# A change to a kernel

A Trainium2 kernel in raw Bass. Each change is traced through the code before it is run; then its result is given, and at the end why.

## The inputs

From the reference program:

~~~python
kernel_name = 'mk_gnn_resnorm_d4_gnn_r8_f93c7e'
~~~

The reference program's inputs, by name, type and shape:

~~~text
x: float32 [6250, 128]
src: int32 [106250]
dst: int32 [106250]
edge_type_40: int32 [106250]
L0_gnn_rFeatures: float32 [40, 128]
L0_gnn_relation_weights: float32 [40, 128, 128]
L0_gnn_loop_weight: float32 [128, 128]
L1_gnn_W: float32 [128, 256]
L1_gnn_att_src: float32 [4, 64]
L1_gnn_att_dst: float32 [4, 64]
L1_gnn_bias: float32 [256]
L1_gnn_fc_w: float32 [256, 128]
L1_gnn_fc_b: float32 [128]
L2_gnn_W_proj: float32 [128, 128]
L2_gnn_score_src: float32 [1, 4, 32]
L2_gnn_score_tgt: float32 [1, 4, 32]
L2_gnn_W_skip: float32 [128, 128]
L2_gnn_bias: float32 [128]
~~~

## The kernel

This version passes the check below. Parts that the changes do not touch are left out, as marked.

~~~python
import concourse.bass as bass
from concourse import mybir
from contextlib import ExitStack
fp32 = mybir.dt.float32
bf16 = mybir.dt.bfloat16
i32 = mybir.dt.int32
u8 = mybir.dt.uint8
ALU = mybir.AluOpType
ACT = mybir.ActivationFunctionType
AX = mybir.AxisListType
DVE_ENGINE = [mybir.EngineType.DVE]
PE_ENGINE = [mybir.EngineType.PE]
P = 128
D = 128
# ... lines 15 to 17 left out
HEADS = 4
F1 = 64
F2 = 32
CAPS, CD = 8, 16
ROUTINGS = 6
NT = -(-N // P)
NTP = NT + 1
# ... lines 25 to 40 left out
BIG = 1e30
def sweep(eng, stages, tiles=None, count=NQ, straight=False):
# ... lines 43 to 48 left out
    first, last = 2, (count - 4) // RING
    for k in range(-4, first * RING):
        peeled(k)
    def turn(i):
        if tiles is not None:
            tiles.load(i * RING + tiles.offset, RING)
        for s in range(RING):
            for off, fn in stages:
                fn(i * RING + (s + off), (s + off) % RING)
# ... lines 58 to 65 left out
def gnn_resnorm_kernel(nc, x_in, src_in, dst_in, type_in, rfeat, relw, loopw,
# ... lines 67 to 69 left out
    with ctx:
        def sb(name, shape, dt, where=ctx):
            return where.enter_context(nc.sbuf_tensor(name, shape, dt))
        def sem(name, where=None):
            if where is None:
                return ctx.enter_context(nc.semaphore(name))
            where.sems.append(nc.alloc_semaphore(name))
            return where.sems[-1]
# ... lines 78 to 87 left out
        ps = ctx.enter_context(nc.psum_tensor("ps", [P, 8, 512], fp32))
        y_tab = nc.dram_tensor("y_tab", [NP * R, D], fp32, kind="Internal").ap()
        t1_tab = nc.dram_tensor("t1_tab", [NP, HEADS * F1 + HEADS + SPLIT_W], fp32, kind="Internal").ap()
        t2_tab = nc.dram_tensor("t2_tab", [NP, HEADS * F2 + HEADS], fp32, kind="Internal").ap()
# ... lines 92 to 97 left out
        x_sb = sb("x_sb", [P, NTP, D], fp32)
        ident = sb("ident", [P, P], fp32)
# ... lines 100 to 107 left out
        early = ctx.enter_context(ExitStack())
        y_row = sb("y_row", [P, NCH], i32, early)
        dl_f = sb("dl_f", [P, NCH], fp32, early)
        with Phase() as ph:
# ... lines 112 to 202 left out
                    def link(ins):
                        n[0] += 1
                        ins.then_inc(s_v, 1)
                        dve.wait_ge(s_v, n[0])
# ... lines 207 to 401 left out
            UN = 4
            GROUPS = NTP * GRP // UN
# ... lines 404 to 437 left out
                def _(pool):
                    for j in range(EJ):
                        nc.gpsimd.indirect_dma_start(
                            out=rec_tab, out_offset=bass.IndirectOffsetOnAxis(ap=row_i[:, j:j + 1], axis=0),
                            in_=pay[:, j, :], in_offset=None).then_inc(s_sc, 16)
                    pool.wait_ge(s_sc, 16 * EJ)
# ... lines 444 to 466 left out
        with Phase() as ph:
# ... lines 468 to 475 left out
            with nc.Block() as block:
                @block.sync
                def _(sp):
                    sp.dma_start(rec[:], rec_tab[0:SLOTS, :].rearrange("(p c) w -> p c w", p=P)).then_inc(s_r, 16)
                    sp.wait_ge(s_d, BL)
                    for b in range(BL):
                        rows = min(P, NCH - b * P)
                        sp.dma_start(dl_tab[b * P:b * P + rows, :], dl_t[0:rows, b, :]).then_inc(s_o, 16)
                    sp.wait_ge(s_o, 16 * BL)
                @block.vector
                def _(dve):
# ... lines 487 to 491 left out
                    for b in range(BL):
                        rows = min(P, NCH - b * P)
                        dve.wait_ge(s_t, b + 1)
                        v.tensor_copy(dl_t[0:rows, b, :], ps[0:rows, b, 0:P]).then_inc(s_d, 1)
                    dve.wait_ge(s_c, 3)
                @block.tensor
                def _(pe):
                    pe.wait_ge(s_c, 1)
                    for b in range(BL):
                        rows = min(P, NCH - b * P)
                        nc.tensor.transpose(ps[0:rows, b, 0:P], dl_f[:, b * P:b * P + rows], ident[:])\
                          .then_inc(s_t, 1)
# ... lines 504 to 546 left out
                q, c = at
                return self.sets[q // RING][q % RING * CQ + c]
        def keep_warm(bank, n):
            for _ in range(n):
                nc.tensor.matmul(ps[:, bank, :], ident_b[:], ident_b[:].unsqueeze(1).broadcast_to([P, 4, P]),
                                 start=True, stop=True)
        def hot_quad(q, out_ap, op=ALU.is_equal):
# ... lines 554 to 625 stand in the diff
            var = sb(f"var_{name}", [P, NTP], fp32, ph)
            std = sb(f"std_{name}", [P, NTP], fp32, ph)
            s_cen = sem(f"centred_{name}", ph)
            s_sq = sem(f"squared_{name}", ph)
            s_var = sem(f"variances_{name}", ph)
            s_std = sem(f"deviations_{name}", ph)
            def dve_part(dve, link):
                v = nc.vector
                link(v.tensor_reduce(mean[:], x_sb[:], AX.X, ALU.add))
                link(v.tensor_scalar(mean[:], mean[:], 1.0 / D, None, ALU.mult))
                v.tensor_tensor(x_sb[:], x_sb[:], mean[:].unsqueeze(2).broadcast_to([P, NTP, D]),
                                ALU.subtract).then_inc(s_cen, 1)
                dve.wait_ge(s_sq, 1)
                link(v.tensor_reduce(var[:], sq[:], AX.X, ALU.add))
                v.tensor_scalar(var[:], var[:], 1.0 / D, 1e-5, ALU.mult, ALU.add).then_inc(s_var, 1)
                dve.wait_ge(s_std, 1)
                link(v.reciprocal(std[:], std[:]))
                link(v.tensor_tensor(x_sb[:], x_sb[:], std[:].unsqueeze(2).broadcast_to([P, NTP, D]), ALU.mult))
            def act_part(act):
                act.wait_ge(s_cen, 1)
                nc.scalar.activation(sq[:], x_sb[:], ACT.Square).then_inc(s_sq, 1)
                act.wait_ge(s_var, 1)
                nc.scalar.activation(std[:], var[:], ACT.Sqrt).then_inc(s_std, 1)
            return dve_part, act_part
        def linker(dve, s, base=0):
            count = [0]
            def link(ins):
                count[0] += 1
                ins.then_inc(s, 1)
                dve.wait_ge(s, base + count[0])
            return link
        acc0 = ctx.enter_context(ExitStack())
        acc = sb("acc", [P, NTP, HEADS * F1 + HEADS], fp32, acc0)
        with Phase() as ph:
            W = D + 1
# ... lines 661 to 672 left out
            with nc.Block() as block:
                @block.sync
                def _(sp):
                    def targets(q, s):
                        if not isinstance(q, int) or q >= RING:
                            sp.wait_ge(s_byt, (q - RING) * 2 + 1)
                        sp.dma_start(dl_b[:, s, :], dl_tab.rearrange("(q c) e -> q (c e)", c=CQ)[bass.ds(q, 1), :]
                                     .broadcast_to([P, CQ * P])).then_inc(s_dl[s], 16)
                    def keep_bytes(q, s):
# ... lines 682 to 684 left out
                        sp.dma_start(hb_tab[:, bass.ds(q * CQ, CQ), :], bytes_0[:, s]).then_inc(s_bst[s], 16)
# ... lines 686 to 689 left out
                def _(pool):
                    pool.wait_ge(s_ini, 2)
                    gather = gather_quads(pool, y_tab, y_row, ring, s_gath, s_sum, D)
                    sweep(pool, [(0, gather)], straight=True)
                @block.vector
                def _(dve):
                    nc.vector.memset(acc[:], 0.0).then_inc(s_ini, 1)
# ... lines 697 to 710 left out
                    tiles = TilesAhead(DVE_ENGINE)
# ... lines 712 to 721 left out
                    sweep(dve, [(1, hot), (0, add), (0, hot_bytes),
                                (0, tiles.ahead)], straight=True)
                @block.tensor
                def _(pe):
                    def total(q, s):
                        pe.wait_ge(s_hot, q + 1)
                        pe.wait_ge(s_gath[s], gathered(q, s))
                        if not isinstance(q, int) or q >= 2:
                            pe.wait_ge(s_acc, (q - 1) * CQ)
                        for c in range(CQ):
                            last = nc.tensor.matmul(ps[:, (s % 2) * CQ + c, 0:W], hots[:, s, c, :], ring[:, s, c, :],
# ... lines 733 to 782 stand in the diff
            link(v.tensor_tensor(rest, exact, parts(0), ALU.subtract))
# ... lines 784 to 864 stand in the diff
            HP = 3 * HEADS
            with Phase() as ph:
                ring = sb(f"ring_{name}", [P, RING, CQ, RW], fp32, ph)
                others = sb(f"others_{name}", [P, RING, CQ, P], bf16, ph)
                parts = sb(f"slot_parts_{name}", [P, RING, CQ * HP], bf16, ph)
                lines = sb(f"lines_{name}", [CQ * HP, RING, P], bf16, ph)
                place_no = sb(f"place_no_{name}", [CQ * HP, CQ * HEADS], fp32, ph)
# ... lines 872 to 878 left out
                s_l = sem(f"arithmetic_{name}", ph)
# ... lines 880 to 888 left out
                def turned(s):
                    return ps[0:CQ * HP, 4 + s % 2, 0:P // 2].bitcast(bf16)
# ... lines 891 to 1014 left out
                def _(act):
                    act.wait_ge(s_m, 1)
                    nc.scalar.activation(own[:], own[:], ACT.Exp).then_inc(s_g, 1)
        def attend_pairs(name, f, t_tab, keep_tab, exp_n, own):
            hf = HEADS * f
            W = hf + HEADS
# ... lines 1021 to 1023 left out
            OC = 2 * OP
# ... lines 1025 to 1141 left out
                        def add(g, a):
                            dve.wait_ge(s_sum, g * OP + a + 1)
                            if g or a:
                                dve.wait_ge(s_acc, g * OP + a)
                            t = acc[:, bass.ds(tiles[g % 4 * OP + a], 1), 0:W].rearrange("p t w -> p (t w)")
                            v.tensor_tensor(t, ps[:, a, 0:W], t, ALU.add).then_inc(s_acc, 1)
# ... lines 1148 to 1228 left out
        def attend_batches(name, f, t_tab, a_dst, last_neg, top_neg):
            hf = HEADS * f
            W = hf + HEADS
            HW = 3 * HEADS
            BC = 16
            NB = NCH // BC
            ZR, HR, WR, NR = 3, 3, 2, 4
            GROUPS = ((0, 3), (3, 6), (6, 9), (9, 12), (12, 14), (14, 16))
            NG = len(GROUPS)
            with Phase() as ph:
# ... lines 1239 to 1284 left out
                with nc.Block() as block:
                    @block.sync
                    def _(sp):
                        for b in range(NB):
                            if b >= HR:
                                sp.wait_ge(s_hot, b - HR + 1)
                            sp.dma_start(hb[:, b % HR], hb_tab[:, b * BC:(b + 1) * BC, :]).then_inc(s_hb[b % HR], 16)
# ... lines 1292 to 1383 left out
                    def _(act):
# ... lines 1385 to 1389 left out
                        def shift(b):
# ... lines 1391 to 1398 left out
                            nc.scalar.activation(msg[:, b % WR, :, hf:W], low[:, b % WR], ACT.Exp,
                                                 bias=neg[:, s:s + 1]).then_inc(s_e, 1)
# ... lines 1401 to 1412 left out
                    def _(pe):
                        tiles = TilesAhead(PE_ENGINE)
                        pe.wait_ge(s_ini, 1)
                        def expand(b):
# ... lines 1417 to 1420 left out
                            for c in range(BC):
                                at = b * BC + c
                                last = nc.tensor.matmul(
# ... lines 1424 to 1426 left out
                            last.then_inc(s_exp, 1)
                        def lanes(b):
                            pe.wait_ge(s_lt, b + 1)
                            nc.tensor.transpose(lane_row(b), lane_top[:, b % NR, :], ident[:]).then_inc(s_row, 1)
                        def spread_top(b):
                            pe.wait_ge(s_rt, b + 1)
                            nc.tensor.matmul(spread(b), one_row[:], run_top[0:1, b % NR:b % NR + 1], start=True, stop=True)\
                              .then_inc(s_bc, 1)
                        def totals(b):
                            pe.wait_ge(s_hot, b + 1)
                            for n, (c0, c1) in enumerate(GROUPS):
# ... lines 1438 to 1443 left out
                                for c in range(c0, c1):
                                    last = nc.tensor.matmul(sums(c), hots[:, b % WR, c, :], msg[:, b % WR, c, :],
                                                            start=True, stop=True)
                                last.then_inc(s_sum, 1)
                        for b in range(-2, NB):
# ... lines 1449 to 1453 left out
                            if b + 2 < NB:
                                expand(b + 2)
                                if b + 3 < NB:
                                    tiles.load(b + 3)
        with Phase() as l1:
            a_src = sb("a_src1", [P, NTP, HEADS], fp32, l1)
            a_dst = sb("a_dst1", [P, NTP, HEADS], fp32, l1)
            most = sb("most1", [P, NTP, HEADS], fp32, l1)
# ... lines 1462 to 1517 stand in the diff
                s_l = sem(f"arithmetic_{name}", ph)
                with nc.Block() as block:
                    @block.vector
                    def _(dve):
                        ln_dve(dve, linker(dve, s_l))
# ... lines 1523 to 1557 stand in the diff
                        link(v.tensor_scalar(den[:], den[:], 1e-16, None, ALU.add))
                        link(v.reciprocal(den[:], den[:]))
                        link(v.tensor_tensor(den[:], den[:], rf, ALU.mult))
                        a = acc[:, :, 0:D]
                        link(v.tensor_tensor(a.rearrange("p t (h f) -> p t h f", f=F2),
# ... lines 1563 to 1569 stand in the diff
                        dve.wait_ge(s_ex, 1)
                        link(v.scalar_tensor_tensor(out=x_sb[:], in0=low[:], scalar=-1.0, in1=x_sb[:],
                                                    op0=ALU.add, op1=ALU.add))
                    @block.scalar
                    def _(act):
                        nc.scalar.activation(last_neg[:], last_neg[:], ACT.Exp, bias=top_neg[:, 0:1], scale=-1.0)\
                          .then_inc(s_rf, 1)
                        act.wait_ge(s_low, 1)
                        nc.scalar.activation(low[:], low[:], ACT.Exp).then_inc(s_ex, 1)
        normalize_block("ln2")
        acc0.close()
        early.close()
        with Phase() as l3:
# ... lines 1583 to 1587 left out
            def capsule_norm(dve, link, src, dst, s_from, s_to, base):
# ... lines 1589 to 1591 left out
                nc.vector.nop().then_inc(s_from, 1)
# ... lines 1593 to 1598 left out
            with Phase() as ph:
                s_l = sem("arithmetic_u0", ph)
# ... lines 1601 to 1604 left out
                with nc.Block() as block:
                    @block.vector
                    def _(dve):
                        v = nc.vector
                        link = linker(dve, s_l)
                        capsule_norm(dve, link, x_sb, unit, s_f, s_t, 0)
                        v.nop().then_inc(s_u, 1)
                    @block.scalar
                    def _(act):
                        nc.scalar.activation(u[:], x_sb[:], ACT.Square).then_inc(s_t, 1)
                        act.wait_ge(s_f, 1)
                        nc.scalar.activation(nrm[:], nrm[:], ACT.Sqrt).then_inc(s_t, 1)
                    @block.sync
                    def _(sp):
                        sp.wait_ge(s_u, 1)
                        sp.dma_start(x3_tab.rearrange("(t p) d -> p t d", p=P), unit[:]).then_inc(s_o, 16)
                        sp.wait_ge(s_o, 16)
            def first_round(name):
                OC = 8
                NO = NCH // OC
                ZR, WR = 5, 2
                with Phase() as ph:
                    z = sb(f"z_{name}", [P, ZR, OC, D], fp32, ph)
                    hb = sb(f"hot_bytes_{name}", [P, ZR, OC, 2 * P], u8, ph)
                    wide = sb(f"wide_{name}", [P, WR, OC, P], fp32, ph)
# ... lines 1630 to 1832 left out
            def later_rounds(name, rounds):
                OP = 4
                NO = NPAIR // OP
                OC = 2 * OP
# ... lines 1837 to 2098 left out
                    def _(dve):
                        link = linker(dve, s_l)
                        link(nc.vector.tensor_tensor(x_sb[:], x_sb[:], u[:], ALU.add))
                        ln_dve(dve, link)
                        nc.vector.nop().then_inc(s_x, 1)
                    @block.scalar
                    def _(act):
                        ln_act(act)
                    @block.sync
                    def _(sp):
                        sp.wait_ge(s_x, 1)
                        sp.dma_start(out[0:(NT - 1) * P, :].rearrange("(t p) d -> p t d", p=P),
                                     x_sb[:, 0:NT - 1, :]).then_inc(s_o, 16)
                        sp.dma_start(out[(NT - 1) * P:N, :], x_sb[0:LAST, NT - 1, :]).then_inc(s_o, 16)
                        sp.wait_ge(s_o, 32)
# ... lines 2114 to 2131 left out
~~~

## The check

Each version is built for the chip and then run in the instruction-level simulator with its race detector on. The run must end, and the outputs must be finite and agree with the reference within bounds. A version can fail by a data race, a semaphore race, a deadlock, NaN or inf, wrong values, a read of memory that it has not written, or a refusal by the build. The simulator fills memory that was never written with NaN and refuses most reads of bytes that still belong to an earlier tile. The race detector takes semaphore waits and drains, with what follows from them, as order. Queue order serves between TensorE's matmuls and transposes, except in the row-tile case below; on another engine it does not order a compute instruction's write after an earlier compute instruction's read, whatever the distance. It also counts as data races, when nothing orders them, two engines on one PSUM bank and 32-partition quadrant, reads included; two matmuls from different row tiles of one tiling mode into one bank and quadrant; and two Pool instructions in which different Q7 cores both read or both write the same 16 partitions, the cores being counted from each operand's start partition. A wait on an engine's compute instruction covers its earlier compute instructions. Most reads of SBUF or PSUM bytes last written under another tensor's name are refused, padding included.

## Change 1, to the kernel above

~~~diff
--- before.py
+++ after.py
@@ -554,72 +554,6 @@
             return nc.vector.tensor_tensor(
                 out_ap, lane[:].unsqueeze(1).broadcast_to([P, CQ, P]),
                 dl_f[:, bass.ds(q * CQ, CQ)].unsqueeze(2).broadcast_to([P, CQ, P]), op)
-        def project(name, ph, k, weights, width):
-            xs = sb(f"xs_{name}", [P, 2, k * P], fp32, ph)
-            xt = sb(f"xt_{name}", [P, 2, k * P], fp32, ph)
-            s_xs = sem(f"staged_{name}", ph)
-            s_tp = sem(f"transposed_{name}", ph)
-            s_xt = sem(f"stationary_{name}", ph)
-            s_mm = sem(f"product_{name}", ph)
-            s_ev = sem(f"product_read_{name}", ph)
-            def tiles(eng, body):
-                for t in range(2):
-                    body(t, t, True)
-                with eng.Fori(1, NTP // 2 - 1) as i:
-                    for s in range(2):
-                        body(2 * i + s, s, False)
-                for t in range(NTP - 2, NTP):
-                    body(t, t % 2, False)
-            def act_part(act, tile):
-                def stage(t, s, early):
-                    if not early:
-                        act.wait_ge(s_tp, t - 1)
-                    nc.scalar.activation(xs[:, s], tile(t), ACT.Copy).then_inc(s_xs, 1)
-                tiles(act, stage)
-            def pe_part(pe):
-                def turn(t, s, early):
-                    pe.wait_ge(s_xs, t + 1)
-                    if not early:
-                        pe.wait_ge(s_xt, t - 1)
-                    for b in range(k):
-                        last = nc.tensor.transpose(ps[:, 4 + s, b * P:(b + 1) * P],
-                                                   xs[:, s, b * P:(b + 1) * P], ident[:])
-                    last.then_inc(s_tp, 1)
-                def product(t, s, early):
-                    pe.wait_ge(s_xt, t + 1)
-                    if not early:
-                        pe.wait_ge(s_ev, t - 1)
-                    for b in range(k):
-                        last = nc.tensor.matmul(ps[:, s, 0:width], xt[:, s, b * P:(b + 1) * P],
-                                                weights[:, b, :], start=b == 0, stop=b == k - 1)
-                    last.then_inc(s_mm, 1)
-                def step(t, s, early):
-                    product(t, s, early)
-                    if not isinstance(t, int) or t + 2 < NTP:
-                        turn(t + 2, s, False)
-                turn(0, 0, True)
-                turn(1, 1, True)
-                tiles(pe, step)
-            def dve_part(dve, read, ready=None):
-                def copy(t, s, early):
-                    dve.wait_ge(s_tp, t + 1)
-                    if not early:
-                        dve.wait_ge(s_mm, t - 1)
-                    nc.vector.tensor_copy(xt[:, s], ps[:, 4 + s, 0:k * P]).then_inc(s_xt, 1)
-                def step(t, s, early):
-                    dve.wait_ge(s_mm, t + 1)
-                    if ready is not None and not early:
-                        ready(t, s)
-                    read(t, s).then_inc(s_ev, 1)
-                    if not isinstance(t, int) or t + 2 < NTP:
-                        copy(t + 2, s, False)
-                copy(0, 0, True)
-                copy(1, 1, True)
-                tiles(dve, step)
-                dve.wait_ge(s_ev, NTP)
-            return act_part, pe_part, dve_part
-        def tile_of(big):
-            return lambda t: big[:, bass.ds(t, 1), :].rearrange("p t d -> p (t d)")
         def normalizer(name, ph):
             sq = sb(f"sq_{name}", [P, NTP, D], fp32, ph)
             mean = sb(f"mean_{name}", [P, NTP], fp32, ph)
@@ -733,50 +667,6 @@
                                                     start=True, stop=True)
                         last.then_inc(s_sum, 1)
                     sweep(pe, [(0, total)], straight=True)
-        with Phase() as ph:
-            h0 = sb("h0", [P, NTP, D], fp32, ph)
-            wl = sb("wl", [P, 1, D], fp32, ph)
-            deg = sb("deg", [P, NTP], fp32, ph)
-            s_w = sem("loop_weight_in", ph)
-            s_l = sem("arithmetic_0", ph)
-            s_deg = sem("degrees_0", ph)
-            s_rt = sem("degree_roots_0", ph)
-            s_h = sem("h_ready_0", ph)
-            act_p, pe_p, dve_p = project("l0", ph, 1, wl, D)
-            ln_dve, ln_act = normalizer("l0", ph)
-            with nc.Block() as block:
-                @block.sync
-                def _(sp):
-                    sp.dma_start(wl[:, 0, :], loopw).then_inc(s_w, 16)
-                    sp.wait_ge(s_w, 16)
-                @block.vector
-                def _(dve):
-                    v = nc.vector
-                    link = linker(dve, s_l)
-                    v.tensor_scalar(deg[:], acc[:, :, D], 1.0, None, ALU.max).then_inc(s_deg, 1)
-                    dve.wait_ge(s_rt, 1)
-                    link(v.reciprocal(deg[:], deg[:]))
-                    v.tensor_tensor(h0[:], acc[:, :, 0:D], deg[:].unsqueeze(2).broadcast_to([P, NTP, D]),
-                                    ALU.mult).then_inc(s_h, 1)
-                    dve.wait_ge(s_h, 1)
-                    def read(t, s):
-                        a = acc[:, bass.ds(t, 1), 0:D].rearrange("p t d -> p (t d)")
-                        return v.tensor_tensor(a, ps[:, s, 0:D], tile_of(h0)(t), ALU.add)
-                    dve_p(dve, read)
-                    link(v.scalar_tensor_tensor(out=x_sb[:], in0=acc[:, :, 0:D], scalar=0.0, in1=x_sb[:],
-                                                op0=ALU.max, op1=ALU.add))
-                    ln_dve(dve, link)
-                @block.scalar
-                def _(act):
-                    act.wait_ge(s_deg, 1)
-                    nc.scalar.activation(deg[:], deg[:], ACT.Sqrt).then_inc(s_rt, 1)
-                    act.wait_ge(s_h, 1)
-                    act_p(act, tile_of(h0))
-                    ln_act(act)
-                @block.tensor
-                def _(pe):
-                    pe.wait_ge(s_w, 16)
-                    pe_p(pe)
         def split_bf16(link, exact, parts, rest):
             v = nc.vector
             link(v.tensor_copy(parts(0), exact))
@@ -784,81 +674,304 @@
             link(v.tensor_copy(parts(1), rest))
             link(v.tensor_tensor(rest, rest, parts(1), ALU.subtract))
             link(v.tensor_copy(parts(2), rest))
-        def attention_tables(name, ph, f, w_in, s_in, d_in, skip_in, t_tab, a_src, a_dst, skip, split):
+        PIECES = ((0, 16), (16, 32), (32, NTP))
+        FOURS = [(a, min(a + 4, NTP)) for a in range(0, NTP, 4)]
+        def piece_of(g):
+            return min(g // 4, 2)
+        def dense_layer(name, ph, first, k, f, fc_in, fc_b, h_b, w_in, s_in, d_in, skip_in, skip_b,
+                        t_tab, a_src, a_dst, skip):
             hf = HEADS * f
             wide = hf + 2 * HEADS + (D if skip_in is not None else 0)
-            wts = sb(f"wts_{name}", [P, 1, wide], fp32, ph)
+            NG = len(FOURS)
+            RS = 3
+            turn_a, made_a, turn_b = ((0, 1), (2, 3), (4, 5)) if first else ((0, 1, 2, 3), (4, 5), (6, 7))
+            made_b = (6, 7, 0, 1, 2, 3) if first else (0, 1, 2, 3, 4, 5)
+            feats = acc[:, :, 0:k * D]
+            st_a = sb(f"stationary_a_{name}", [P, 2, k, 4 * P], fp32, ph)
+            st_b = sb(f"stationary_b_{name}", [P, 2, 4 * P], fp32, ph)
+            fc = sb(f"fc_{name}", [P, k, D], fp32, ph)
+            wts = sb(f"wts_{name}", [P, wide], fp32, ph)
             att = sb(f"att_{name}", [P, 2, hf], fp32, ph)
-            prod = sb(f"attw_{name}", [P, 2, hf], fp32, ph)
-            rows = sb(f"rows_{name}", [P, 2, hf + HEADS], fp32, ph)
-            if split:
+            attw = sb(f"attw_{name}", [P, 2, hf], fp32, ph)
+            rows = sb(f"rows_{name}", [P, RS, 4, hf + 2 * HEADS], fp32, ph)
+            sq = sb(f"sq_{name}", [P, NTP, D], fp32, ph)
+            mean = sb(f"mean_{name}", [P, NTP], fp32, ph)
+            var = sb(f"var_{name}", [P, NTP], fp32, ph)
+            std = sb(f"std_{name}", [P, NTP], fp32, ph)
+            den = sb(f"den_{name}", [P, NTP, 1 if first else HEADS], fp32, ph)
+            if first:
                 parts = sb(f"parts_{name}", [P, NTP, 3, HEADS], bf16, ph)
                 rest = sb(f"parts_rest_{name}", [P, NTP, HEADS], fp32, ph)
-            s_w = sem(f"weights_in_{name}", ph)
+            else:
+                fcb_b = sb(f"fcb_b_{name}", [P, D], fp32, ph)
+                h_col = sb(f"h_col_{name}", [P, k], fp32, ph)
+                skip_bb = sb(f"skip_bb_{name}", [P, D], fp32, ph)
+            s_fc = sem(f"first_weights_in_{name}", ph)
+            s_w = sem(f"table_weights_in_{name}", ph)
             s_l = sem(f"arithmetic_{name}", ph)
-            s_wt = sem(f"weights_ready_{name}", ph)
+            s_deg = sem(f"degrees_{name}", ph)
+            s_rt = sem(f"degree_roots_{name}", ph)
+            s_wr = sem(f"first_weights_ready_{name}", ph)
+            s_wt = sem(f"table_weights_ready_{name}", ph)
+            s_h = sem(f"features_ready_{name}", ph)
+            s_ta = sem(f"features_turned_{name}", ph)
+            s_sa = sem(f"features_stationary_{name}", ph)
+            s_ma = sem(f"products_made_{name}", ph)
+            s_c = sem(f"products_added_{name}", ph)
+            s_cen = sem(f"centred_{name}", ph)
+            s_sq = sem(f"squared_{name}", ph)
+            s_var = sem(f"variances_{name}", ph)
+            s_std = sem(f"deviations_{name}", ph)
+            s_nrm = sem(f"normalized_{name}", ph)
+            s_tb = sem(f"x_turned_{name}", ph)
+            s_sb = sem(f"x_stationary_{name}", ph)
+            s_mb = sem(f"rows_made_{name}", ph)
             s_rows = sem(f"rows_ready_{name}", ph)
-            s_all = sem(f"all_tiles_{name}", ph)
-            s_st = [sem(f"rows_stored_even_{name}", ph), sem(f"rows_stored_odd_{name}", ph)]
-            s_as = sem(f"scores_stored_{name}", ph)
-            act_p, pe_p, dve_p = project(name, ph, 1, wts, wide)
-            tab = t_tab.rearrange("(t p) w -> t p w", p=P)
+            s_as = sem(f"scores_copied_{name}", ph)
+            s_all = sem(f"score_parts_ready_{name}", ph)
+            s_ps = sem(f"score_parts_stored_{name}", ph)
+            s_st = [sem(f"rows_stored_{name}_{n}", ph) for n in range(RS)]
+            tab = t_tab.rearrange("(t p) w -> p t w", p=P)
             with nc.Block() as block:
                 @block.sync
                 def _(sp):
-                    sp.dma_start(wts[:, 0, 0:hf], w_in).then_inc(s_w, 16)
+                    sp.dma_start(fc[:], fc_in.rearrange("(k d) n -> d k n", d=P)).then_inc(s_fc, 16)
+                    if not first:
+                        for n in range(k):
+                            sp.dma_start(h_col[:, n:n + 1], h_b[n * P:(n + 1) * P].rearrange("(d o) -> d o", o=1))\
+                              .then_inc(s_fc, 16)
+                        sp.dma_start(fcb_b[:], fc_b.unsqueeze(0).broadcast_to([P, D])).then_inc(s_fc, 16)
+                    sp.dma_start(wts[:, 0:hf], w_in).then_inc(s_w, 16)
                     sp.dma_start(att[:, 0, :], s_in.unsqueeze(0).broadcast_to([P, hf])).then_inc(s_w, 16)
                     sp.dma_start(att[:, 1, :], d_in.unsqueeze(0).broadcast_to([P, hf])).then_inc(s_w, 16)
                     if skip_in is not None:
-                        sp.dma_start(wts[:, 0, hf + 2 * HEADS:wide], skip_in).then_inc(s_w, 16)
-                    with sp.Fori(0, NTP // 2) as i:
-                        for s in range(2):
-                            sp.wait_ge(s_rows, 2 * i + (s + 1))
-                            sp.dma_start(tab[bass.ds(2 * i + s, 1), :, 0:hf + HEADS].rearrange("t p w -> (t p) w"),
-                                         rows[:, s, :]).then_inc(s_st[s], 16)
-                    if split:
+                        sp.dma_start(wts[:, hf + 2 * HEADS:wide], skip_in).then_inc(s_w, 16)
+                        sp.dma_start(skip_bb[:], skip_b.unsqueeze(0).broadcast_to([P, D])).then_inc(s_w, 16)
+                    for g, (a, b) in enumerate(FOURS):
+                        sp.wait_ge(s_rows, b)
+                        sp.dma_start(tab[:, a:b, 0:hf + HEADS], rows[:, g % RS, 0:b - a, 0:hf + HEADS])\
+                          .then_inc(s_st[g % RS], 16)
+                    if first:
                         sp.wait_ge(s_all, 1)
                         sp.dma_start(t_tab[:, hf + HEADS:].rearrange("(t p) w -> p t w", p=P),
-                                     parts[:].rearrange("p t k h -> p t (k h)").bitcast(fp32)).then_inc(s_as, 16)
-                        sp.wait_ge(s_as, 16)
-                    for s in range(2):
-                        sp.wait_ge(s_st[s], 16 * (NTP // 2))
+                                     parts[:].rearrange("p t k h -> p t (k h)").bitcast(fp32)).then_inc(s_ps, 16)
+                        sp.wait_ge(s_ps, 16)
+                    for r in range(RS):
+                        sp.wait_ge(s_st[r], 16 * len(range(r, NG, RS)))
                 @block.vector
                 def _(dve):
                     v = nc.vector
                     link = linker(dve, s_l)
-                    dve.wait_ge(s_w, 48 if skip_in is None else 64)
-                    link(v.tensor_tensor(prod[:], att[:], wts[:, 0:1, 0:hf].broadcast_to([P, 2, hf]), ALU.mult))
-                    v.tensor_reduce(wts[:, 0, hf:hf + 2 * HEADS],
-                                    prod[:].rearrange("p a (h f) -> p (a h) f", f=f), AX.X, ALU.add)\
-                     .then_inc(s_wt, 1)
-                    def free(t, s):
-                        dve.wait_ge(s_st[s], t // 2 * 16 if isinstance(t, int) else (t - s) * 8)
-                    def read(t, s):
-                        if not split and isinstance(t, int) and t == NT:
-                            v.memset(rows[:, s, hf:hf + HEADS], -BIG)
-                            v.tensor_copy(rows[:, s, 0:hf], ps[:, s, 0:hf]).then_inc(s_rows, 1)
+                    if first:
+                        v.tensor_scalar(den[:, :, 0], acc[:, :, D], 1.0, None, ALU.max).then_inc(s_deg, 1)
+                        dve.wait_ge(s_fc, 16)
+                        v.tensor_tensor(fc[:, 0, :], fc[:, 0, :], ident[:], ALU.add).then_inc(s_wr, 1)
+                        dve.wait_ge(s_rt, 1)
+                        link(v.reciprocal(den[:], den[:]))
+                    else:
+                        link(v.reciprocal(den[:], acc[:, :, k * D:k * D + HEADS]))
+                    for a, b in PIECES:
+                        if first:
+                            v.tensor_tensor(feats[:, a:b, :], acc[:, a:b, 0:D],
+                                            den[:, a:b, :].broadcast_to([P, b - a, D]), ALU.mult).then_inc(s_h, 1)
                         else:
-                            v.tensor_copy(rows[:, s, :], ps[:, s, 0:hf + HEADS]).then_inc(s_rows, 1)
-                        if split:
-                            v.tensor_copy(a_src[:, bass.ds(t, 1), :].rearrange("p t h -> p (t h)"),
-                                          ps[:, s, hf:hf + HEADS])
-                        if skip is not None:
-                            v.tensor_copy(skip[:, bass.ds(t, 1), :].rearrange("p t h -> p (t h)"),
-                                          ps[:, s, hf + 2 * HEADS:wide])
-                        return v.tensor_copy(a_dst[:, bass.ds(t, 1), :].rearrange("p t h -> p (t h)"),
-                                             ps[:, s, hf + HEADS:hf + 2 * HEADS])
-                    dve_p(dve, read, free)
-                    if split:
-                        split_bf16(link, a_src[:], lambda k: parts[:, :, k, :], rest[:])
+                            v.tensor_tensor(feats[:, a:b, :].rearrange("p t (h f) -> p t h f", h=HEADS),
+                                            acc[:, a:b, 0:k * D].rearrange("p t (h f) -> p t h f", h=HEADS),
+                                            den[:, a:b, :].unsqueeze(3).broadcast_to([P, b - a, HEADS, k * D // HEADS]),
+                                            ALU.mult).then_inc(s_h, 1)
+                    if not first:
+                        dve.wait_ge(s_fc, 64)
+                        link(v.tensor_tensor(x_sb[:], x_sb[:], fcb_b[:].unsqueeze(1).broadcast_to([P, NTP, D]), ALU.add))
+                    dve.wait_ge(s_w, 48 if skip_in is None else 80)
+                    link(v.tensor_tensor(attw[:], att[:], wts[:, 0:hf].unsqueeze(1).broadcast_to([P, 2, hf]), ALU.mult))
+                    v.tensor_reduce(wts[:, hf:hf + 2 * HEADS], attw[:].rearrange("p a (h f) -> p (a h) f", f=f),
+                                    AX.X, ALU.add).then_inc(s_wt, 1)
+                    def add(g):
+                        a, b = FOURS[g]
+                        dve.wait_ge(s_ma, g + 1)
+                        made = ps[:, made_a[g % 2], 0:(b - a) * D].rearrange("p (t d) -> p t d", d=D)
+                        if first:
+                            v.scalar_tensor_tensor(out=x_sb[:, a:b, :], in0=made, scalar=0.0, in1=x_sb[:, a:b, :],
+                                                   op0=ALU.max, op1=ALU.add).then_inc(s_c, 1)
+                        else:
+                            v.tensor_tensor(x_sb[:, a:b, :], made, x_sb[:, a:b, :], ALU.add).then_inc(s_c, 1)
+                    def centre(p):
+                        a, b = PIECES[p]
+                        dve.wait_ge(s_c, NG if p == 2 else 4 * p + 4)
+                        link(v.tensor_reduce(mean[:, a:b], x_sb[:, a:b, :], AX.X, ALU.add))
+                        link(v.tensor_scalar(mean[:, a:b], mean[:, a:b], 1.0 / D, None, ALU.mult))
+                        v.tensor_tensor(x_sb[:, a:b, :], x_sb[:, a:b, :],
+                                        mean[:, a:b].unsqueeze(2).broadcast_to([P, b - a, D]), ALU.subtract)\
+                         .then_inc(s_cen, 1)
+                    def variance(p):
+                        a, b = PIECES[p]
+                        dve.wait_ge(s_sq, p + 1)
+                        link(v.tensor_reduce(var[:, a:b], sq[:, a:b, :], AX.X, ALU.add))
+                        v.tensor_scalar(var[:, a:b], var[:, a:b], 1.0 / D, 1e-5, ALU.mult, ALU.add).then_inc(s_var, 1)
+                    def scale(p):
+                        a, b = PIECES[p]
+                        dve.wait_ge(s_std, p + 1)
+                        link(v.reciprocal(std[:, a:b], std[:, a:b]))
+                        dve.wait_ge(s_cen, p + 1)
+                        v.tensor_tensor(x_sb[:, a:b, :], x_sb[:, a:b, :],
+                                        std[:, a:b].unsqueeze(2).broadcast_to([P, b - a, D]), ALU.mult)\
+                         .then_inc(s_nrm, 1)
+                    def read(g):
+                        a, b = FOURS[g]
+                        r = g % RS
+                        if g >= RS:
+                            dve.wait_ge(s_st[r], 16 * (g // RS))
+                            dve.wait_ge(s_as, g - RS + 1)
+                        for t in range(a, b):
+                            made = ps[:, made_b[t % 6], :]
+                            dve.wait_ge(s_mb, t + 1)
+                            if skip is not None:
+                                v.tensor_tensor(skip[:, t, :], made[:, hf + 2 * HEADS:wide], skip_bb[:], ALU.add)
+                            if t == NT and not first:
+                                v.memset(rows[:, r, t - a, hf:hf + HEADS], -BIG)
+                                v.tensor_copy(rows[:, r, t - a, hf + HEADS:], made[:, hf + HEADS:hf + 2 * HEADS])
+                                v.tensor_copy(rows[:, r, t - a, 0:hf], made[:, 0:hf]).then_inc(s_rows, 1)
+                            else:
+                                v.tensor_copy(rows[:, r, t - a, :], made[:, 0:hf + 2 * HEADS]).then_inc(s_rows, 1)
+                    for g in range(4):
+                        add(g)
+                    centre(0)
+                    for g in range(4, 8):
+                        add(g)
+                    variance(0)
+                    centre(1)
+                    scale(0)
+                    for g in range(8, NG):
+                        add(g)
+                    variance(1)
+                    centre(2)
+                    scale(1)
+                    read(0)
+                    variance(2)
+                    read(1)
+                    scale(2)
+                    for g in range(2, NG):
+                        read(g)
+                    dve.wait_ge(s_nrm, 3)
+                    if first:
+                        dve.wait_ge(s_as, NG)
+                        split_bf16(link, a_src[:], lambda n: parts[:, :, n, :], rest[:])
                         v.nop().then_inc(s_all, 1)
+                @block.gpsimd
+                def _(pool):
+                    for g, (a, b) in enumerate(FOURS):
+                        pool.wait_ge(s_rows, b)
+                        if first:
+                            nc.gpsimd.tensor_copy(a_src[:, a:b, :], rows[:, g % RS, 0:b - a, hf:hf + HEADS])
+                        nc.gpsimd.tensor_copy(a_dst[:, a:b, :], rows[:, g % RS, 0:b - a, hf + HEADS:])\
+                          .then_inc(s_as, 1)
                 @block.scalar
                 def _(act):
-                    act_p(act, tile_of(x_sb))
+                    def turned(g):
+                        a, b = FOURS[g]
+                        act.wait_ge(s_ta, g + 1)
+                        if g >= 2:
+                            act.wait_ge(s_ma, g - 1)
+                        for n in range(k):
+                            out_ap = st_a[:, g % 2, n, 0:(b - a) * P]
+                            in_ap = ps[:, turn_a[g % 2 * k + n], 0:(b - a) * P]
+                            if first:
+                                nc.scalar.activation(out_ap, in_ap, ACT.Copy).then_inc(s_sa, 1)
+                            else:
+                                nc.scalar.activation(out_ap, in_ap, ACT.Relu, bias=h_col[:, n:n + 1]).then_inc(s_sa, 1)
+                    def square(p):
+                        a, b = PIECES[p]
+                        act.wait_ge(s_cen, p + 1)
+                        nc.scalar.activation(sq[:, a:b, :], x_sb[:, a:b, :], ACT.Square).then_inc(s_sq, 1)
+                    def root(p):
+                        a, b = PIECES[p]
+                        act.wait_ge(s_var, p + 1)
+                        nc.scalar.activation(std[:, a:b], var[:, a:b], ACT.Sqrt).then_inc(s_std, 1)
+                    def x_turned(g):
+                        a, b = FOURS[g]
+                        act.wait_ge(s_tb, g + 1)
+                        if g >= 2:
+                            act.wait_ge(s_mb, FOURS[g - 2][1])
+                        nc.scalar.activation(st_b[:, g % 2, 0:(b - a) * P], ps[:, turn_b[g % 2], 0:(b - a) * P], ACT.Copy)\
+                          .then_inc(s_sb, 1)
+                    if first:
+                        act.wait_ge(s_deg, 1)
+                        nc.scalar.activation(den[:], den[:], ACT.Sqrt).then_inc(s_rt, 1)
+                    else:
+                        act.wait_ge(s_fc, 64)
+                    for g in range(8):
+                        turned(g)
+                    square(0)
+                    turned(8)
+                    root(0)
+                    turned(9)
+                    turned(10)
+                    square(1)
+                    turned(11)
+                    turned(12)
+                    root(1)
+                    square(2)
+                    x_turned(0)
+                    x_turned(1)
+                    root(2)
+                    for g in range(2, NG):
+                        x_turned(g)
                 @block.tensor
                 def _(pe):
+                    def turn(g):
+                        a, b = FOURS[g]
+                        pe.wait_ge(s_h, piece_of(g) + 1)
+                        if g >= 2:
+                            pe.wait_ge(s_sa, k * (g - 1))
+                        for n in range(k):
+                            for t in range(a, b):
+                                last = nc.tensor.transpose(ps[:, turn_a[g % 2 * k + n], (t - a) * P:(t - a + 1) * P],
+                                                           feats[:, t, n * P:(n + 1) * P], ident[:])
+                        last.then_inc(s_ta, 1)
+                    def product(g):
+                        a, b = FOURS[g]
+                        pe.wait_ge(s_sa, k * (g + 1))
+                        if g >= 2:
+                            pe.wait_ge(s_c, g - 1)
+                        for t in range(a, b):
+                            for n in range(k):
+                                last = nc.tensor.matmul(ps[:, made_a[g % 2], (t - a) * D:(t - a + 1) * D],
+                                                        st_a[:, g % 2, n, (t - a) * P:(t - a + 1) * P], fc[:, n, :],
+                                                        start=n == 0, stop=n == k - 1)
+                        last.then_inc(s_ma, 1)
+                    def x_turn(g):
+                        a, b = FOURS[g]
+                        pe.wait_ge(s_nrm, piece_of(g) + 1)
+                        if g >= 2:
+                            pe.wait_ge(s_sb, g - 1)
+                        for t in range(a, b):
+                            last = nc.tensor.transpose(ps[:, turn_b[g % 2], (t - a) * P:(t - a + 1) * P],
+                                                       x_sb[:, t, :], ident[:])
+                        last.then_inc(s_tb, 1)
+                    def row(g):
+                        a, b = FOURS[g]
+                        pe.wait_ge(s_sb, g + 1)
+                        for t in range(a, b):
+                            if t >= 6:
+                                pe.wait_ge(s_rows, t - 5)
+                            nc.tensor.matmul(ps[:, made_b[t % 6], 0:wide], st_b[:, g % 2, (t - a) * P:(t - a + 1) * P],
+                                             wts[:], start=True, stop=True).then_inc(s_mb, 1)
+                    if first:
+                        pe.wait_ge(s_wr, 1)
+                    else:
+                        pe.wait_ge(s_fc, 64)
+                    turn(0)
+                    for g in range(NG):
+                        if g + 1 < NG:
+                            turn(g + 1)
+                        product(g)
+                    x_turn(0)
                     pe.wait_ge(s_wt, 1)
-                    pe_p(pe)
+                    pe.wait_ge(s_c, NG)
+                    for g in range(NG):
+                        if g + 1 < NG:
+                            x_turn(g + 1)
+                        row(g)
         def source_maximum(name, f, t_tab, keep_tab, most):
             W = HEADS * f + HEADS
             RW = W + SPLIT_W
@@ -1462,56 +1575,12 @@
             own = sb("own1", [P, NTP, HEADS], fp32, l1)
             exp_n = sb("exp_n1", [P, NTP, 3, 2 * HEADS], bf16, l1)
             with Phase() as ph:
-                attention_tables("t1", ph, F1, w1, att_s.rearrange("h f -> (h f)"), att_d.rearrange("h f -> (h f)"),
-                                 None, t1_tab, a_src, a_dst, None, True)
+                dense_layer("d1", ph, True, 1, F1, loopw, None, None, w1, att_s.rearrange("h f -> (h f)"),
+                            att_d.rearrange("h f -> (h f)"), None, None, t1_tab, a_src, a_dst, None)
             source_maximum("m1", F1, t1_tab, k1_tab, most)
             with Phase() as ph:
                 target_rows("n1", ph, a_src, a_dst, most, exp_n, own)
             attend_pairs("e1", F1, t1_tab, k1_tab, exp_n, own)
-        with Phase() as ph:
-            HF = HEADS * F1
-            g1 = sb("g1", [P, NTP, HF], fp32, ph)
-            wf = sb("wf", [P, 2, D], fp32, ph)
-            b_b = sb("b1_b", [P, HF], fp32, ph)
-            fb_b = sb("fb_b", [P, D], fp32, ph)
-            den = sb("den1", [P, NTP, HEADS], fp32, ph)
-            s_w = sem("fc_in", ph)
-            s_l = sem("arithmetic_f1", ph)
-            s_g = sem("g_ready", ph)
-            s_b = sem("bias_added_1", ph)
-            act_p, pe_p, dve_p = project("f1", ph, 2, wf, D)
-            with nc.Block() as block:
-                @block.sync
-                def _(sp):
-                    sp.dma_start(wf[:], fcw.rearrange("(k d) n -> d k n", d=P)).then_inc(s_w, 16)
-                    sp.dma_start(b_b[:], bias1.unsqueeze(0).broadcast_to([P, HF])).then_inc(s_w, 16)
-                    sp.dma_start(fb_b[:], fcb.unsqueeze(0).broadcast_to([P, D])).then_inc(s_w, 16)
-                    sp.wait_ge(s_w, 48)
-                @block.vector
-                def _(dve):
-                    v = nc.vector
-                    link = linker(dve, s_l)
-                    dve.wait_ge(s_w, 48)
-                    link(v.reciprocal(den[:], acc[:, :, HF:HF + HEADS]))
-                    link(v.tensor_tensor(g1[:].rearrange("p t (h f) -> p t h f", f=F1),
-                                         acc[:, :, 0:HF].rearrange("p t (h f) -> p t h f", f=F1),
-                                         den[:].unsqueeze(3).broadcast_to([P, NTP, HEADS, F1]), ALU.mult))
-                    link(v.tensor_tensor(g1[:], g1[:], b_b[:].unsqueeze(1).broadcast_to([P, NTP, HF]), ALU.add))
-                    v.tensor_scalar(g1[:], g1[:], 0.0, None, ALU.max).then_inc(s_g, 1)
-                    v.tensor_tensor(x_sb[:], x_sb[:], fb_b[:].unsqueeze(1).broadcast_to([P, NTP, D]), ALU.add)\
-                     .then_inc(s_b, 1)
-                    dve.wait_ge(s_b, 1)
-                    def read(t, s):
-                        return v.tensor_tensor(tile_of(x_sb)(t), ps[:, s, 0:D], tile_of(x_sb)(t), ALU.add)
-                    dve_p(dve, read)
-                @block.scalar
-                def _(act):
-                    act.wait_ge(s_g, 1)
-                    act_p(act, tile_of(g1))
-                @block.tensor
-                def _(pe):
-                    pe.wait_ge(s_w, 48)
-                    pe_p(pe)
         def normalize_block(name):
             with Phase() as ph:
                 ln_dve, ln_act = normalizer(name, ph)
@@ -1523,35 +1592,27 @@
                     @block.scalar
                     def _(act):
                         ln_act(act)
-        normalize_block("ln1")
         with Phase() as l2:
             a_dst = sb("a_dst2", [P, NTP, HEADS], fp32, l2)
             last_neg = sb("last_neg2", [P, NTP], fp32, l2)
             top_neg = sb("top_neg2", [P, 1], fp32, l2)
             skip = sb("skip2", [P, NTP, D], fp32, l2)
             with Phase() as ph:
-                attention_tables("t2", ph, F2, wproj, sc_s.rearrange("a h f -> (a h f)"),
-                                 sc_t.rearrange("a h f -> (a h f)"), wskip, t2_tab, None, a_dst, skip, False)
+                dense_layer("d2", ph, False, 2, F2, fcw, fcb, bias1, wproj, sc_s.rearrange("a h f -> (a h f)"),
+                            sc_t.rearrange("a h f -> (a h f)"), wskip, bias2, t2_tab, None, a_dst, skip)
             attend_batches("e2", F2, t2_tab, a_dst, last_neg, top_neg)
             with Phase() as ph:
-                b_b = sb("b2_b", [P, D], fp32, ph)
                 low = sb("low2", [P, NTP, D], fp32, ph)
                 den = sb("den2", [P, NTP, HEADS], fp32, ph)
-                s_w = sem("bias2_in", ph)
                 s_l = sem("arithmetic_f2", ph)
                 s_low = sem("negatives_2", ph)
                 s_rf = sem("reference_maxima_2", ph)
                 s_ex = sem("exponentials_f2", ph)
                 with nc.Block() as block:
-                    @block.sync
-                    def _(sp):
-                        sp.dma_start(b_b[:], bias2.unsqueeze(0).broadcast_to([P, D])).then_inc(s_w, 16)
-                        sp.wait_ge(s_w, 16)
                     @block.vector
                     def _(dve):
                         v = nc.vector
                         link = linker(dve, s_l)
-                        dve.wait_ge(s_w, 16)
                         dve.wait_ge(s_rf, 1)
                         rf = last_neg[:].unsqueeze(2).broadcast_to([P, NTP, HEADS])
                         link(v.tensor_tensor(den[:], acc[:, :, D:D + HEADS], rf, ALU.mult))
@@ -1563,7 +1624,6 @@
                                              a.rearrange("p t (h f) -> p t h f", f=F2),
                                              den[:].unsqueeze(3).broadcast_to([P, NTP, HEADS, F2]), ALU.mult))
                         link(v.tensor_tensor(a, a, skip[:], ALU.add))
-                        link(v.tensor_tensor(a, a, b_b[:].unsqueeze(1).broadcast_to([P, NTP, D]), ALU.add))
                         v.tensor_scalar(low[:], a, 0.0, None, ALU.min).then_inc(s_low, 1)
                         link(v.scalar_tensor_tensor(out=x_sb[:], in0=a, scalar=0.0, in1=x_sb[:],
                                                     op0=ALU.max, op1=ALU.add))
~~~

### Trace

1. Hunks in order.
 - Hunk 1 removes `project` and `tile_of`.
 - Hunk 2 removes the layer-0 dense block (`h0`, `wl`, `deg` and their semaphores).
 - Hunk 3 replaces `attention_tables` by `dense_layer`: `st_a`, `st_b`, a `rows` ring of 3, LayerNorm buffers, 20-odd semaphores, all eight PSUM banks and a Pool section. It also adds `PIECES` and `FOURS`.
 - Hunk 4 calls it as `d1` and drops the `f1` block.
 - Hunk 5 drops `ln1` and calls it as `d2`, with `bias2` folded into `skip`.
 - Hunk 6 removes the `bias2` add.

2. Group count. The scalar program names `turned(8)` to `turned(12)` literally, so `NG` must be 13, meaning NTP is 49 to 52. The removed loops ran `NTP // 2` pairs, which makes it 50 or 52. N itself is left out. `PIECES` ends fall on group edges: 16 is four groups, 32 is eight. `piece_of` gives 0 for g 0..3, 1 for 4..7 and 2 for 8..12.

3. Load counts.
 - `s_fc`: first has one DMA (16). Second has fc, two `h_col` and `fcb_b`, which is 64, the value waited for.
 - `s_w`: three DMAs make 48; with `skip_in` and `skip_b`, 80.
 - Each wait asks for the full total, so the Trainium skill's DMA page on partial increments is respected.
 - `fc` is used by PE after `s_wr` or `s_fc`; `h_col` by ACT after `s_fc` 64; `wts` by PE after `s_wt`, which DVE raises after waiting on `s_w`.

4. Algebra. Layer 0 was `h0@W + h0`; now `fc + ident` gives `h0@(W+I)`, followed by max 0 and adding x. Layer f1 was relu(g + bias1) before the product. Now ACT applies `Relu` with `bias=h_col[:, n:n + 1]` after the transpose, where a partition is a feature, so element p of column n must be bias1[128n+p]; the DMA slice `h_b[n * P:(n + 1) * P]` loads just that. `fcb_b` enters x_sb before the products. `bias2` enters through `skip`, which matches the removed line in hunk 6.

5. In-place features. `feats` aliases `acc[:, :, 0:k*D]`. Does scaling destroy the denominator? First reads column D=128, outside 0:128, and then `den` is linked. Second reads 256:260, outside 0:256, also linked. Each piece multiply reads and writes the same elements in one instruction. PE turns tiles of a piece only after `s_h`, and later pieces are disjoint tiles.

6. Phase A banks, first: turn 0,1; made 2,3. Second: turn 0..3 with index `g % 2 * 2 + n`; made 4,5.
 - `turn(2)` waits for `s_sa` k*1, so ACT has read group 0's banks.
 - ACT `turned(2)` waits for `s_ma` 1, so product 0 has consumed its `st_a` slot.
 - `product(2)` waits for `s_c` 1, so add 0 has left the bank.
 - `turn(12)` and `product(12)` wait 11k and 11, likewise right.
 - With k=2 each column range runs start then accumulate before the next range's start clears the bank bits. Finished data stay, since only bits are cleared.

7. Phase B banks. First: turn 4,5, rows 6,7,0,1,2,3. Could `row` at t=2 hit ACT reading bank 0? `product(12)` waited for `s_sa` 13k, so every turned read is complete. Could t=4 hit DVE in bank 2? `pe.wait_ge(s_c, NG)` closes that. Second: turn 6,7 are untouched by phase A, rows 0..5 fall under the same two waits. At t=6 the wait is `s_rows` 1, tile 0 read; at t=49 it is 44, tile 43, the former holder of the bank. The `skip` read precedes the `s_rows` copy on DVE and is covered. 264 columns fit one bank.

8. `st_b`: `x_turned(2)` waits for `s_mb` 4, the end of row 0. `x_turn(2)` waits for `s_sb` 1. Both are sufficient.

9. Row ring. `read(3)` waits for `s_st[0]` 16 and `s_as` 1; `read(12)` waits for `s_st[0]` 64, the fourth store in slot 0, and `s_as` 10, groups 0..9. These cover both readers of the slot. A later store on the same semaphore is issued only after `s_rows`, hence after that wait, so no other increment can meet it. Final SP waits: slot 0 has five groups (80), slots 1 and 2 four (64). In the sentinel tile the memset and both copies write disjoint columns, and the last one signals.

10. Normalization. `centre` waits for `s_c` 4, 8, 13. Square is ordered by `s_cen`, variance by `s_sq`, root by `s_var`, scale by `s_std`. Scale writes x_sb after ACT's square read, which `s_sq` already put before it. Same-engine chains through mean, var and std are linked or semaphored.

11. Deadlock search.
 - DVE adds 0..7 need `turned(7)`, which stands before `square(0)`.
 - `variance(0)` needs square 0; `scale(0)` needs `root(0)`, behind `turned(8)`. That needs `turn(8)`, behind `product(6)` and `s_c` 5, already met.
 - `turned(12)` needs `product(10)` and thus add 8, after `scale(0)`, which is free by then.
 - `root(1)` follows `turned(12)`, enough for adds to reach 12.
 - `read(0)` needs `x_turned(0)`, after `square(2)`, whose `centre(2)` came earlier in DVE order.
 - `read(1)` needs `x_turned(1)`, before `root(2)`. `variance(2)` precedes `read(1)`, and `scale(2)` precedes `read(2)`.
 - `x_turn(8)` needs `s_nrm` 3, available by then.
 No cycle is found.

12. Pool. Operands are SBUF only, all starting at partition 0, so each core keeps its own partitions. `a_src` is split by DVE after `s_as` NG. In the second call no engine waits for the last Pool copies into `a_dst`. Does the block end order them? The layer-0 vector section prints `sweep(dve, ...)` as its last line with no closing `s_acc` wait, and the removed block's first DVE instruction read `acc` straight after. That is a same-engine read after write the detector would flag without ordering at the block's end. The evidence is good but indirect, since `add` and Block's exit are not printed.

13. Legality and space. The `skip` add and the x_sb adds take one PSUM input each; PSUM evacuations write fp32 into SBUF. First-layer buffers are about 55 KB. The second's are smaller than the 51 KB `g1` plus staging that stood beside `acc` before, apart from `skip` (about 25 KB, already there in the old t2 phase). No tight total appears.

14. Pads and leftovers. Most of the accumulation lines are left out; the own-term design suggests positive sums. Uses of `project` or `tile_of` in omitted lines cannot be seen; `normalizer` remains for ln2.

15. Weighing. No fault is found in counts, banks or order. The riskiest new access is Pool's final `a_dst` write in `d2`, which rests on ordering at the block's end, indicated by the unclosed layer-0 `sweep`. The nearest PSUM hazard is closed by `pe.wait_ge(s_c, NG)`. The forecast is a pass, with a race on `a_dst` as the leading alternative.

Verdict before the run: it passes the check (chance of passing: 82 in 100).

### Result

The version passed the check.

## Why change 1 passed

A near version failed with a data race:

~~~text
PsumBankConflict: PSUM bank conflict (core 0): PE WRITE(ps) and the earlier DVE READ(ps) both use PSUM bank 6, partitions 0-31, and nothing orders them: the earlier instruction is DVE instruction #2283 and engine PE is only synchronized with DVE instructions through #2281.
Prior Instruction I-20589 : DVE TensorCopy wait:S[rows_made_d1]>=1 out=[dt.float32@rows_d1_set:[[3168, 128], [1, 264]]] in=[dt.float32@ps_set+3072:[[4096, 128], [1, 264]]]  update:S[rows_ready_d1]++1
[cut]
~~~

From that version to this one:

~~~diff
--- before.py
+++ after.py
@@ -727,5 +727,4 @@
             s_sb = sem(f"x_stationary_{name}", ph)
             s_mb = sem(f"rows_made_{name}", ph)
-            s_ev = sem(f"rows_read_{name}", ph)
             s_rows = sem(f"rows_ready_{name}", ph)
             s_as = sem(f"scores_copied_{name}", ph)
@@ -835,5 +834,4 @@
                             else:
                                 v.tensor_copy(rows[:, r, t - a, :], made[:, 0:hf + 2 * HEADS]).then_inc(s_rows, 1)
-                            v.nop().then_inc(s_ev, 1)
                     for g in range(4):
                         add(g)
@@ -956,5 +954,5 @@
                         for t in range(a, b):
                             if t >= 6:
-                                pe.wait_ge(s_ev, t - 5)
+                                pe.wait_ge(s_rows, t - 5)
                             nc.tensor.matmul(ps[:, made_b[t % 6], 0:wide], st_b[:, g % 2, (t - a) * P:(t - a + 1) * P],
                                              wts[:], start=True, stop=True).then_inc(s_mb, 1)
~~~

The tightest place is the reuse of PSUM banks by the row products. `made_b[t % 6]` gives tile 6 the bank of tile 0, which is bank 6 in the first call. PE must not write it while DVE still copies tile 0 out. `pe.wait_ge(s_rows, t - 5)` asks for 1 at t = 6. That increment sits on the `tensor_copy` which reads the bank, so it fires when the copy completes. In the second call the `skip` add reads the same bank earlier on DVE, and a wait on an engine's compute instruction covers its earlier compute instructions.

The near version waited on `s_ev`, raised by `v.nop().then_inc(s_ev, 1)` after the copy. The PSUM page says a nop runs on the sequencer, which waits only for earlier instructions to be dispatched. Its increment is therefore no completion signal. The message fits: DVE instruction #2283, a TensorCopy reading at `ps_set+3072` (512 fp32 per bank, so bank 6) after `rows_made_d1` >= 1, is tile 0's copy, and PE is synchronized only through #2281. The PE write is likely tile 6's matmul, since the message does not print it. The deciding rule is the skill page's, and the checker's message agrees with it.

On a chip. No chip run of this version is shown, and a pass in the simulator leaves that open.

The trace in hindsight. The forecast was right. Step 7 decided it: at t = 6 the wait is `s_rows` 1, and it saw that the `skip` read precedes the signalling copy. It did not say that an increment on a trailing `nop`, with no wait on the copy before it, would not do, which is what the near version got wrong. The recount gives 13 groups, 80 and 64 for the final store waits, 44 at t = 49, and about 55 KB for the first call at 50 tiles. Step 12 inferred ordering at the block's end from partly printed code. Step 14's positive sums rested on left-out lines. The pass settles both for this checker and these inputs: no race on `a_dst` and no bad value was reported.

To carry over. When a change recycles PSUM banks between TensorE and VectorE, check that the semaphore freeing a bank covers the last instruction that reads it, as an increment on that instruction or on a later compute instruction of its engine does. An increment on a trailing `nop`, with no wait on the read and no drain before it, does not show that the read has finished.
